# A change to a kernel

A Trainium2 kernel in raw Bass. Each change is traced through the code before it is run; then its result is given, and at the end why.

## The inputs

From the reference program:

~~~python
kernel_name = 'mk_conv_preact_d2_conv_nchw64_r2_66e8d2'
~~~

The reference program's inputs, by name, type and shape:

~~~text
x: float32 [16, 32, 64, 64]
L0_conv_w: float32 [32, 32, 3, 3]
L0_conv_b: float32 [32]
L0_conv_w_child: float32 [32, 32, 3, 3]
L0_conv_b_child: float32 [32]
L0_conv_gate: float32 [1]
L1_conv_dictionary: float32 [512, 256]
~~~

## The kernel

This version passes the check below. Parts that the changes do not touch are left out, as marked.

~~~python
import numpy as np
import concourse.bass as bass
import concourse.mybir as mybir
from contextlib import ExitStack
F32 = mybir.dt.float32
BF16 = mybir.dt.bfloat16
U32 = mybir.dt.uint32
ALU = mybir.AluOpType
ACT = mybir.ActivationFunctionType
AX = mybir.AxisListType
def build_program(nc, x_in, w_in, b_in, wc_in, bc_in, gate_in, dict_in, out):
    IMAGES, C, H, W = x_in.shape
    P = 128
    ATOM_DIM, ATOMS = dict_in.shape
    PATCH = 4
    GR = H // PATCH
    PIX = GR * W
    PAD_W = W + 2
    STEPS = 5
    IMG_R = 4
    ROUNDS = IMAGES // IMG_R
    TILES = 4
    CHUNKS = ATOMS // P
# ... lines 24 to 29 left out
    JUNK = 3
# ... lines 31 to 33 left out
    with ctx:
        def sb(name, shape, dt=F32):
            return ctx.enter_context(nc.sbuf_tensor(name, shape, dt))
# ... lines 37 to 42 stand in the diff
        iota = sb("iota", [P, ATOMS])
        iota_short = sb("iota_short", [P, ATOMS], BF16)
# ... lines 45 to 53 left out
        d_t = sb("d_t", [P, CHUNKS, PATCH, P])
# ... lines 55 to 58 left out
        xb = sb("xb", [P, 2, GR, PAD_W])
# ... lines 60 to 62 left out
        rows = [sb(f"rows{s}", [P, STEPS - 1, TILES, ATOMS]) for s in range(2)]
# ... lines 64 to 72 left out
        idx_u = [sb(f"idx_u{s}", [P, STEPS, TILES], U32) for s in range(2)]
# ... lines 74 to 82 left out
        rd = [sb(f"rd{s}", [P, TILES, STEPS]) for s in range(2)]
        c_neg = [sb(f"c_neg{s}", [P, TILES]) for s in range(2)]
# ... lines 85 to 94 stand in the diff
        xb_first = rows[0][:, :, :, :].rearrange("p j t n -> p (j t n)")[:, 0:2 * GR * PAD_W].rearrange(
            "p (m g w) -> p m g w", m=2, w=PAD_W)
# ... lines 97 to 103 stand in the diff
        unread_first = three_images(diag[1][:, :, :, :].rearrange("p t j n -> p (t j n)"))
        iota_i = junk[:, 0:2, :].rearrange("p a n -> p (a n)").bitcast(U32)
# ... lines 106 to 112 stand in the diff
        d_loaded = sem("d_loaded")
        pads_zero = sem("pads_zero")
# ... lines 115 to 129 left out
        xb_loaded = [sem(f"xb_loaded{m}") for m in range(2)]
# ... lines 131 to 139 left out
        conv_done = sem("conv_done")
# ... lines 141 to 150 left out
        rows_in = [[sem(f"rows_in{s}_{j}") for j in range(STEPS - 1)] for s in range(2)]
        dx_ready = [sem(f"dx_ready{s}") for s in range(2)]
# ... lines 153 to 160 stand in the diff
        y_done = sem("y_done")
        y_stored = sem("y_stored")
        dve_step = sem("dve_step")
        pool_step = sem("pool_step")
        block = ctx.enter_context(nc.Block())
        held = {eng: sem(f"held_{name}") for name, eng in (('pool', nc.gpsimd), ('pe', nc.tensor), ('act', nc.scalar), ('dve', nc.vector))}
        def b_part(f, m):
            return xb_first[:, m - 2] if isinstance(f, int) and f == 0 and m >= 2 else xb[:, m % 2]
# ... lines 169 to 173 left out
        def hold(eng, signal, value):
            eng.wait_ge(signal, value)
            eng.sem_inc(held[eng], 1)
        @block.sync
        def _(sp):
            def rows_of(image, q):
# ... lines 180 to 184 left out
            def load_a(n, m):
                src = source(n)
                for q in range(PATCH):
                    down = q // (PATCH - 1)
                    sp.dma_start(xa[channels(q), m, down:GR + down, 1:W + 1], rows_of(src, q)).then_inc(xa_loaded[m], 16)
            def load_b(n, part, loaded):
                src = source(n)
                for q in range(PATCH):
                    up = q // (PATCH - 1)
                    sp.dma_start(part[channels(q), 0:GR - up, 1:W + 1], rows_of(src, q + 1)).then_inc(loaded, 16)
            def for_all_groups(t):
                return t.rearrange("(a o) n -> a o n", a=1).to_broadcast([PATCH, C, t.shape[1]])
            sp.dma_start(gate[:, 0:1], gate_in.rearrange("(a b) -> a b", a=1).to_broadcast([P, 1])).then_inc(gate_loaded, 16)
            for i, (w_d, b_d) in enumerate([(w_in, b_in), (wc_in, bc_in)]):
                sp.dma_start(w_raw[:, i, :],
                             for_all_groups(w_d.rearrange("o i a b -> o (i a b)"))).then_inc(w_loaded, 16)
                sp.dma_start(b_raw[:, i:i + 1],
                             for_all_groups(b_d.rearrange("(o i) -> o i", i=1))).then_inc(w_loaded, 16)
            for m in range(IMG_R):
                load_a(m, m)
            load_b(0, b_part(0, 0), xb_loaded[0])
            d_view = dict_in.rearrange("(c r x) a -> r c (x a)", r=PATCH, x=PATCH)
            for q in range(PATCH):
# ... lines 208 to 241 stand in the diff
            with sp.Fori(1, ROUNDS - 2) as r:
# ... lines 243 to 250 stand in the diff
            n = 0
            def step(ins):
                nonlocal n
                n += 1
                ins.then_inc(pool_step, 1)
                pool.wait_ge(pool_step, n)
            step(nc.gpsimd.memset(ident[:, :], 0.0))
# ... lines 258 to 260 left out
            step(nc.gpsimd.iota(iota_i[:, :], pattern=[[1, ATOMS]], base=0, channel_multiplier=0))
            def put_ones(t, offset):
                step(nc.gpsimd.affine_select(out=t, in_=t, compare_op=ALU.not_equal, fill=1.0,
                                             base=-offset, pattern=[[1, t.shape[1]]], channel_multiplier=-1))
            put_ones(ident[:, :], 0)
            for q in range(1 - PATCH, PATCH):
                put_ones(same_channel[:, :], q * C)
# ... lines 268 to 274 stand in the diff
                    pool.indirect_dma_start(out=rows[s][:, k, t, :], out_offset=None, in_=gram_dram[:, :],
# ... lines 276 to 312 stand in the diff
            def x_sums(f):
                pe.wait_ge(x_stats, 2 * IMG_R * (f + 1))
                mm(conv_ps[:, 0, 0:2 * IMG_R], same_channel[:, :], sum_x[:, :, :].rearrange("p a m -> p (a m)"),
# ... lines 316 to 319 left out
            for c in range(PATCH):
                last = mm(back_ps[0][:, 0, :], ones, d_tmp[:, c, :], c == 0, c == PATCH - 1)
            last.then_inc(d_sq_ps, 1)
            def transpose_atoms():
                pe.wait_ge(d_ready, 1)
                for k in range(CHUNKS):
                    for c in range(PATCH):
                        last = nc.tensor.transpose(back_ps[k][:, c // 2, c % 2 * P:(c % 2 + 1) * P],
                                                   d_sb[:, c, k * P:(k + 1) * P], ident[:, :])
                last.then_inc(d_t_ps, 1)
            def gram_matrix():
                for k in range(CHUNKS):
                    for c in range(PATCH):
                        last = mm(h[1][:, 2 * k, :], d_sb[:, c, k * P:(k + 1) * P], d_sb[:, c, :], c == 0, c == PATCH - 1)
                last.then_inc(gram_ps, 1)
# ... lines 335 to 338 left out
            def conv(f, m):
# ... lines 340 to 344 left out
                for b in range(2):
                    if not (isinstance(f, int) and f == 0 and m == 0):
                        hold(pe, x1_done, 2 * n - 1 + b)
                    for i, kx in enumerate((0, 2, 1)):
                        wk = w_mid[:, m, :] if kx == 1 else w_taps[:, kx, :]
                        rows_ = slice(b * GR // 2, (b + 1) * GR // 2)
                        for half, src in enumerate((xa[:, m], b_part(f, m))):
                            part = slice(half * P // 2, (half + 1) * P // 2)
                            last = mm(conv_ps[part, b, :], wk[:, part], src[:, rows_, kx:kx + W], i == 0, i == 2, True)
                    last.then_inc(conv_done, 1)
            def correlate(f, s):
                pe.wait_ge(z_done, IMG_R * f + 2 * s + 2)
                if not (isinstance(f, int) and f == 0):
                    pe.wait_ge(h_read[s], STEPS * f)
                for t in range(TILES):
                    zt = z[:, 2 * s + t // 2, t % 2 * HALF:(t % 2 + 1) * HALF].rearrange("p (n c) -> p c n", c=PATCH)
                    for c in range(PATCH):
                        last = mm(h[s][:, t, :], zt[:, c, :], d_sb[:, c, :], t % 2 == 0 and c == 0, c == PATCH - 1, True)
                    if t % 2:
                        last.then_inc(h_ready[s], 1)
            def update(r, s, k):
                pe.wait_ge(rows_in[s][k], 16 * TILES * (r + 1))
                for t in range(TILES):
                    pe.wait_ge(diag_ready[s], TILES * (r * (STEPS - 1) + k) + t + 1)
                    for j in range(k + 1):
# ... lines 370 to 393 stand in the diff
                            res = x1[:, n, c:PIX:PATCH]
                        else:
# ... lines 396 to 405 stand in the diff
                conv(0, m)
# ... lines 407 to 409 left out
            correlate(0, 0)
            pe.wait_ge(gram_sb_done, 1)
            pe.wait_ge(d_t_done, 1)
            def body(r, front, behind):
                f = r + 1
                b = r - 1
# ... lines 416 to 431 stand in the diff
                if front:
                    conv(f, 2)
                update(r, 0, 2)
                if front:
                    conv(f, 3)
                update(r, 1, 2)
                if behind:
                    reconstruct(b, 1)
# ... lines 440 to 461 stand in the diff
            nc.scalar.activation(gate[:, 1:2], gate[:, 0:1], ACT.Sigmoid).then_inc(gate_done, 1)
            act.wait_ge(gate_done, 1)
            nc.scalar.activation(gate[:, 2:3], gate[:, 1:2], ACT.Sqrt)
            def x_statistics(f, m, unread=unread):
                hold(act, xa_loaded[m], 16 * PATCH * (f + 1))
                for i, func in enumerate((ACT.Copy, ACT.Square)):
# ... lines 468 to 475 left out
            def norm_x(f, m):
                if m == 0:
                    act.wait_ge(x_params, f + 1)
                act.wait_ge(xb_loaded[m % 2], 16 * PATCH * (2 * f + m // 2))
                bias, scale = gn[:, 0, 9, m:m + 1], gn[:, 0, 8, m:m + 1]
                for part in image_parts(f, m):
                    n_part = part.shape[0]
                    last = nc.scalar.activation(part, part, ACT.Identity, bias=bias[0:n_part], scale=scale[0:n_part])
                last.then_inc(x_normed, 1)
# ... lines 485 to 497 left out
            def norm_y(f, m):
# ... lines 499 to 501 left out
                nc.scalar.activation(z[:, m, :], image_of(x1, n), ACT.Identity,
                                     bias=gn[:, 1, 9, m:m + 1], scale=gn[:, 1, 8, m:m + 1]).then_inc(z_done, 1)
            def scores(r, s, k):
                for b in range(2):
                    act.wait_ge(h_ready[s], 2 * (STEPS * r + k) + b + 1)
                    if b == 0 and not (isinstance(r, int) and r == 0 and k == 0):
                        act.wait_ge(h_read[s], STEPS * r + k)
                    nc.scalar.activation(score[s][:, 2 * b:2 * b + 2, :], h[s][:, 2 * b:2 * b + 2, :], ACT.Abs
                                         ).then_inc(score_ready[s], 1)
            def diags(r, s, k):
                act.wait_ge(dx_ready[s], (STEPS - 1) * r + k + 1)
                if not (isinstance(r, int) and r == 0 and k == 0):
                    act.wait_ge(h_ready[s], 2 * (STEPS * r + k) + 2)
                for t in range(TILES):
# ... lines 516 to 530 stand in the diff
            for m in range(IMG_R):
# ... lines 532 to 536 left out
            act.wait_ge(xb_loaded[0], 16 * PATCH)
            for part in image_parts(0, 0)[1::2]:
                n_part = part.shape[0]
                last = nc.scalar.activation(part, part, ACT.Identity, bias=gn[0:n_part, 0, 9, 0:1],
                                            scale=gn[0:n_part, 0, 8, 0:1])
            last.then_inc(x_normed_act, 1)
# ... lines 543 to 552 left out
            for k in range(CHUNKS):
                last = nc.scalar.activation(d_t[:, k, :, :].rearrange("p c n -> p (c n)"),
                                            back_ps[k][:, :, :].rearrange("p a n -> p (a n)"), ACT.Copy)
            last.then_inc(d_t_done, 1)
            x_statistics(1, 1, unread_first)
            x_statistics(1, 2, unread_first)
            scores(0, 0, 0)
            x_statistics(1, 3, unread_first)
            def body(r, front, behind):
                f = r + 1
                b = r - 1
                if front and behind:
# ... lines 565 to 577 stand in the diff
                if front:
                    norm_x(f, 1)
# ... lines 580 to 592 stand in the diff
                if front:
                    out_conv(f, 1)
                scores(r, 1, 2)
                if front:
                    square_sum(f, 1)
                if front:
# ... lines 599 to 606 left out
                if front:
                    out_conv(f, 3)
                scores(r, 1, 3)
                if front:
                    square_sum(f, 3)
                if behind:
                    out_back(b, 1)
                diags(r, 0, 3)
# ... lines 615 to 645 stand in the diff
            n = 0
            def step(ins):
                nonlocal n
                n += 1
                ins.then_inc(dve_step, 1)
                return n
            def after(count):
                dve.wait_ge(dve_step, count)
            def sync():
                after(n)
# ... lines 656 to 660 left out
            for t in (xa, xb, xb_first):
# ... lines 662 to 666 left out
                step(v.memset(xa[0:3 * C, m, GR, :], 0.0))
# ... lines 668 to 673 stand in the diff
                step(v.memset(rank[:, c:c + 1], 1024.0 * (8 - c)))
# ... lines 675 to 690 left out
            def run(*parts):
                for _ in together(*parts):
                    pass
            def variance(f, which, sums, done):
                g = gn[:, which]
                dve.wait_ge(sums, f + 1)
                first = 1 - which
# ... lines 698 to 711 left out
                v.tensor_scalar(g[:, 4, :], g[:, 3, :], 0.0, GN_EPS, ALU.max, ALU.add).then_inc(done, 1)
            def norm_params(f, which, root_done, done):
# ... lines 714 to 728 left out
                c2 = step(v.tensor_scalar(g[:, 10, :], g[:, 1, :], b_eff[:, 0:1], None, ALU.add))
# ... lines 730 to 735 left out
                dve.sem_inc(done, 1)
                if which == 0:
# ... lines 738 to 742 left out
                    dve.sem_inc(w_mid_ready, 1)
            picked_g = [0, 0]
            picked_h = [0, 0]
            def all_picked(s):
                after(picked_h[s])
                dve.sem_inc(h_read[s], 1)
            def scan(r, s, k, other=iter(()), read=None):
                first = []
                for t in range(TILES):
                    if t % 2 == 0:
                        hold(dve, score_ready[s], 2 * (STEPS * r + k) + t // 2 + 1)
                    first.append(step(v.max(out=top[s][:, t, :], in_=score[s][:, t, :])))
                    if t == 0 and read is not None:
                        all_picked(read)
                    next(other, None)
                for t in range(TILES):
                    after(first[t])
                    step(v.max_index(out=top_i[s][:, t, :], in_max=top[s][:, t, :], in_values=score[s][:, t, :]))
                    next(other, None)
# ... lines 762 to 768 stand in the diff
                    c = step(v.tensor_copy(idx_u[s][:, 0, :], top_i[s][:, :, 0]))
                else:
                    by_rank = rank[:, :].rearrange("p (a c) -> p a c", a=1).to_broadcast([P, TILES, 8])
                    if k == 1:
                        old = idx_u[s][:, 0, :].rearrange("p (t a) -> p t a", a=1)
                        step(v.tensor_tensor(keep[s][:, :, :], top_i[s][:, :, :],
                                             old.to_broadcast([P, TILES, 8]), ALU.not_equal))
                        c = step(v.tensor_tensor(enc[s][:, :, :], top_i[s][:, :, :], by_rank, ALU.add))
                        next(other, None)
                    else:
                        i8 = top_i[s][:, :, :].rearrange("p t (c a) -> p t c a", a=1).to_broadcast([P, TILES, 8, k])
                        old = idx_u[s][:, 0:k, :].rearrange("p j (t a) -> p t a j", a=1).to_broadcast([P, TILES, 8, k])
                        c = step(v.tensor_tensor(free[s][:, :, :, 0:k], i8, old, ALU.not_equal))
                        step(v.tensor_tensor(enc[s][:, :, :], top_i[s][:, :, :], by_rank, ALU.add))
                        after(c)
                        c = step(v.tensor_reduce(keep[s][:, :, :], free[s][:, :, :, 0:k], AX.X, ALU.min))
                        next(other, None)
                    after(c)
                    c = step(v.tensor_tensor(enc[s][:, :, :], enc[s][:, :, :], keep[s][:, :, :], ALU.mult))
                    next(other, None)
                    after(c)
                    c = step(v.tensor_reduce(best[s][:, :], enc[s][:, :, :], AX.X, ALU.max))
                    next(other, None)
                    after(c)
                    c = step(v.tensor_scalar(idx_u[s][:, k, :], best[s][:, :], 1023, None, ALU.bitwise_and))
                    next(other, None)
                    next(other, None)
# ... lines 796 to 803 stand in the diff
                    after(junk_c[junk_n[0] % JUNK])
                place = junk[:, junk_n[0] % JUNK, :]
                if k < MASKED:
                    c = step(v.scalar_tensor_tensor(out=place, in0=iota[:, :], scalar=idx_u[s][:, k, t:t + 1],
                                                    in1=source, op0=ALU.is_equal, op1=ALU.mult, accum_out=dst))
                else:
                    c = step(v.scalar_tensor_tensor(out=place, in0=mask[:, t, :], scalar=1.0,
# ... lines 811 to 814 left out
            def extract(r, s, k, chain, other=iter(())):
# ... lines 816 to 820 left out
                for j in range(k):
                    if j == k - 1:
                        dve.wait_ge(rows_in[s][j], 16 * TILES * (r + 1))
                    for t in range(TILES):
# ... lines 825 to 827 left out
                        next(other, None)
                picked_g[s] = n
                for t in range(TILES):
                    pick(s, t, k, h[s][:, t, :], h_at[s][:, t:t + 1])
                    next(other, None)
                    if k > 0:
                        next(chain)
                picked_h[s] = n
                for _ in other:
                    pass
            def solve(r, s, k):
                T = TILES
                if k > 0:
                    after(picked_g[s])
                    g_b = g_at[s][:, :, 0:k].rearrange("p t (a j) -> p t a j", a=1).to_broadcast([P, T, k, k])
                    c = step(v.tensor_tensor(prod[s][:, :, 0:k, 0:k], n_inv[s][:, :, 0:k, 0:k], g_b, ALU.mult))
                    yield
                    after(c)
                    c = step(v.tensor_reduce(w_vec[s][:, :, 0:k], prod[s][:, :, 0:k, 0:k], AX.X, ALU.add))
                    yield
                    after(c)
# ... lines 849 to 853 left out
                    c2 = step(v.tensor_tensor(prod[s][:, :, 0:k, 0:k],
# ... lines 855 to 859 left out
                    c2 = step(v.tensor_reduce(n_inv[s][:, :, k, 0:k], prod[s][:, :, 0:k, 0:k], AX.X, ALU.add, negate=True))
# ... lines 861 to 871 left out
                yield
                after(c)
                c_b = c_neg[s][:, :].rearrange("p (t a) -> p t a", a=1).to_broadcast([P, T, k + 1])
                c = step(v.tensor_tensor(dx[s][:, :, 0:k + 1], n_inv[s][:, :, k, 0:k + 1], c_b, ALU.mult))
                yield
                after(c)
                if k < STEPS - 1:
# ... lines 879 to 897 stand in the diff
            dve.sem_inc(w_sum_ready, 1)
            dve.wait_ge(w_sum_ps, 1)
            step(v.tensor_scalar(w_scale[:, 0:2], conv_ps[:, 0, 0:2], 1.0 / (PATCH * C * C * TAPS), SCALE_EPS, ALU.mult, ALU.max))
            sync()
            step(v.tensor_scalar(w_scale[:, 2:4], w_scale[:, 0:2], 0.5, None, ALU.mult))
# ... lines 903 to 926 left out
                        step(v.tensor_copy(w_taps[part, :, p * C:(p + 1) * C], w_t[part, 3 * ky:3 * ky + 3, :]))
# ... lines 928 to 933 stand in the diff
                if m > 0:
                    dve.wait_ge(xb_loaded[m] if m < 2 else xb_first_loaded[m - 2], 16 * PATCH)
                for part in image_parts(0, m) if m > 0 else image_parts(0, 0)[0::2]:
                    n_part = part.shape[0]
                    c = step(v.tensor_scalar(part, part, gn[0:n_part, 0, 8, m:m + 1], gn[0:n_part, 0, 9, m:m + 1],
                                             ALU.mult, ALU.add))
                after(c)
                dve.sem_inc(x_normed, 1)
# ... lines 942 to 945 left out
            dve.sem_inc(d_nrm, 1)
# ... lines 947 to 961 left out
            dve.sem_inc(d_ready, 1)
            apply_norm_x(2)
            apply_norm_x(3)
            for m in DVE_SQUARES:
# ... lines 966 to 969 left out
                dve.sem_inc(y_stats, 1)
            run(variance(0, 1, y_stats_ps, y_var))
            run(norm_params(0, 1, y_root, y_params))
            for m in range(IMG_R):
# ... lines 974 to 976 left out
                dve.sem_inc(z_done, 1)
            dve.wait_ge(gram_ps, 1)
            for k in range(CHUNKS):
                step(v.tensor_copy(gram[:, k, :], h[1][:, 2 * k, :]))
            sync()
            for k in range(CHUNKS):
                step(v.scalar_tensor_tensor(out=gram[:, k, k * P:(k + 1) * P], in0=ident[:, :], scalar=DIAG_EPS,
# ... lines 984 to 997 stand in the diff
                        beside[2] = norm_params(f, 0, x_root, x_params)
                    if front and k == 3:
                        beside[3] = variance(f, 1, y_stats_ps, y_var)
                    if front and k == 4:
                        beside[0] = norm_params(f, 1, y_root, y_params)
                    if k:
# ... lines 1004 to 1039 stand in the diff
    import concourse.bacc as _bacc
    from concourse import mybir as _mybir
# ... lines 1042 to 1052 left out
~~~

## The check

Each version is built for the chip and then run in the instruction-level simulator with its race detector on. The run must end, and the outputs must be finite and agree with the reference within bounds. A version can fail by a data race, a semaphore race, a deadlock, NaN or inf, wrong values, a read of memory that it has not written, or a refusal by the build. The simulator fills memory that was never written with NaN and refuses most reads of bytes that still belong to an earlier tile.

## Change 1, to the kernel above

~~~diff
--- before.py
+++ after.py
@@ -37,6 +37,7 @@
         def sem(name):
             return ctx.enter_context(nc.semaphore(name))
         gram_dram = nc.dram_tensor("gram", [ATOMS, ATOMS], F32, kind="Internal").ap()
+        coef_dram = nc.dram_tensor("coef", [IMAGES * ATOMS * 2 * P, 1], F32, kind="Internal").ap()
         ident = sb("ident", [P, P])
         same_channel = sb("same_channel", [P, P])
         center = sb("center", [P, P])
@@ -85,10 +86,11 @@
         dx = [sb(f"dx{s}", [P, TILES, STEPS]) for s in range(2)]
         x_neg = [sb(f"x_neg{s}", [P, TILES, STEPS]) for s in range(2)]
         x_last = [sb(f"x_last{s}", [P, TILES, STEPS]) for s in range(2)]
-        idx_last = [sb(f"idx_last{s}", [P, TILES, STEPS]) for s in range(2)]
-        picked = sb("picked", [P, 2, 2, STEPS, ATOMS])
-        coef_t = sb("coef_t", [P, CHUNKS, 2 * P])
-        spare = picked[:, :, :, :, :].rearrange("p a b j n -> p (a b) (j n)")
+        idx_last = sb("idx_last", [P, TILES, STEPS])
+        place = [sb(f"place{s}", [P, TILES, STEPS], U32) for s in range(2)]
+        first_place = [sb(f"first_place{s}", [P, TILES]) for s in range(2)]
+        coef_t = [sb(f"coef_t{m}", [P, CHUNKS, 2 * P]) for m in range(IMG_R)]
+        spare = rows[1][:, :, :, :].rearrange("p j t n -> p j (t n)")
         w_raw = spare[:, 0, 0:2 * C * TAPS].rearrange("p (i n) -> p i n", i=2)
         w_tmp = spare[:, 1, 0:3 * C * TAPS].rearrange("p (i n) -> p i n", i=3)
         ones = diag[0][:, 0, 0, :]
@@ -97,7 +99,10 @@
         d_tmp = x1[:, IMAGES - 1, :].rearrange("p (c a) -> p c a", a=ATOMS)
         d_norm = x1[:, IMAGES - 2, :].rearrange("p (c a) -> p c a", a=ATOMS)
         w_t = spare[:, 2, 0:TAPS * C].rearrange("p (t c) -> p t c", c=C)
-        gram = coef_t[:, :, :]
+        gram = coef_t[0][:, :, :]
+        zeros = coef_t[1][:, :, :].rearrange("p k n -> p (k n)")
+        def picked(t, j):
+            return rows[0][:, j, t, :] if j < STEPS - 1 else z[:, 0, t * ATOMS:(t + 1) * ATOMS]
         def three_images(t):
             return t.bitcast(BF16)[:, 0:3 * (GR + 1) * W].rearrange("p (a g w) -> p a g w", a=3, w=W)
         unread = three_images(z[:, 0:2, :].rearrange("p m n -> p (m n)"))
@@ -106,7 +111,8 @@
         h = [ctx.enter_context(nc.psum_tensor(f"h{s}", [P, TILES, ATOMS], F32)) for s in range(2)]
         conv_ps = ctx.enter_context(nc.psum_tensor("conv_ps", [P, 2, HALF], F32))
         back_ps = [ctx.enter_context(nc.psum_tensor(f"back_ps{b}", [P, 2, 2 * P], F32)) for b in range(2)]
-        final_ps = conv_ps[:, 0, :].rearrange("p (k n) -> p k n", k=CHUNKS)
+        final_ps = [conv_ps[:, b, :].rearrange("p (k n) -> p k n", k=CHUNKS) for b in range(2)]
+        LAST_ORDER = (0, 2, 3, 1)
         const_done = sem("const_done")
         gate_loaded = sem("gate_loaded")
         w_loaded = sem("w_loaded")
@@ -153,8 +159,10 @@
         diag_ready = [sem(f"diag_ready{s}") for s in range(2)]
         h_read = [sem(f"h_read{s}") for s in range(2)]
         picked_ready = sem("picked_ready")
-        coef_ready = sem("coef_ready")
-        coef_ready_dve = sem("coef_ready_dve")
+        zeros_stored = sem("zeros_stored")
+        x_last_ready = [sem(f"x_last_ready{s}") for s in range(2)]
+        scattered = [sem(f"scattered{m}") for m in range(IMG_R)]
+        coef_loaded = [sem(f"coef_loaded{m}") for m in range(IMG_R)]
         coef_t_ps = sem("coef_t_ps")
         coef_t_done = sem("coef_t_done")
         recon_ps = sem("recon_ps")
@@ -208,34 +216,59 @@
                 sp.dma_start(d_sb[q * C:(q + 1) * C, :, :].rearrange("p x a -> p (x a)"), d_view[q]).then_inc(d_loaded, 16)
             for m in range(1, IMG_R):
                 load_b(m, b_part(0, m), xb_loaded[m] if m < 2 else xb_first_loaded[m - 2])
-            def loads_ahead(f, more=True):
-                for m in range(IMG_R):
-                    n = IMG_R * f + m
-                    if more or m + 2 < IMG_R:
-                        sp.wait_ge(conv_done, 2 * n + 2)
-                    if isinstance(f, int) and f == 0:
-                        if m < 2:
-                            load_b(n + IMG_R, xb[:, m], xb_loaded[m])
-                    elif more or m + 2 < IMG_R:
-                        load_b(n + 2, xb[:, m % 2], xb_loaded[m % 2])
-                    if more:
-                        load_a(n + IMG_R, m)
-            def store(r, m):
+            sp.wait_ge(pads_zero, 1)
+            sp.dma_start(coef_dram.rearrange("(i p n) a -> p i (n a)", p=P, n=CHUNKS * ATOMS),
+                         zeros.rearrange("p (a n) -> p a n", a=1).to_broadcast([P, IMAGES, CHUNKS * ATOMS])
+                         ).then_inc(zeros_stored, 16)
+            def load_ahead(f, m, more=True):
+                n = IMG_R * f + m
+                if more or m + 2 < IMG_R:
+                    sp.wait_ge(conv_done, 2 * n + 2)
+                if isinstance(f, int) and f == 0:
+                    if m < 2:
+                        load_b(n + IMG_R, xb[:, m], xb_loaded[m])
+                elif more or m + 2 < IMG_R:
+                    load_b(n + 2, xb[:, m % 2], xb_loaded[m % 2])
+                if more:
+                    load_a(n + IMG_R, m)
+            def load_coef(r, m):
                 n = IMG_R * r + m
-                sp.wait_ge(y_done, 2 * n + 4)
+                sp.wait_ge(scattered[m], 16 * 2 * STEPS * (r + 1))
+                if not (isinstance(r, int) and r == 0):
+                    sp.wait_ge(recon_ps, 2 * (n - IMG_R) + 2)
+                view = coef_dram.rearrange("(i k p n) a -> i p k (n a)", i=IMAGES, k=CHUNKS, p=P)
+                src = view[n] if isinstance(n, int) else view[bass.ds(n, 1)].rearrange("i p k n -> (i p) k n")
+                sp.dma_start(coef_t[m][:, :, :], src).then_inc(coef_loaded[m], 16)
+            def store(r, m, position=None):
+                n = IMG_R * r + m
+                sp.wait_ge(y_done, 2 * (n if position is None else IMG_R * r + position) + 4)
                 dst = out[n] if isinstance(n, int) else out[bass.ds(n, 1)].rearrange("a c r w -> (a c) r w")
                 src = x1[:, n, :] if isinstance(n, int) else x1[:, bass.ds(n, 1), :].rearrange("p a n -> p (a n)")
                 for q in range(PATCH):
                     sp.dma_start(rows_of(dst, q), src[channels(q)].rearrange("p (g w) -> p g w", w=W)).then_inc(y_stored, 16)
             def body(r, front, more, behind):
-                if behind:
-                    store(r - 1, 0)
-                if front:
-                    loads_ahead(r + 1, more)
-                if behind:
-                    for m in range(1, IMG_R):
-                        store(r - 1, m)
-            loads_ahead(0)
+                b = r - 1
+                if behind:
+                    load_coef(b, 0)
+                if front:
+                    load_ahead(r + 1, 0, more)
+                if behind:
+                    store(b, 0)
+                if front:
+                    load_ahead(r + 1, 1, more)
+                    load_ahead(r + 1, 2, more)
+                if behind:
+                    load_coef(b, 1)
+                if front:
+                    load_ahead(r + 1, 3, more)
+                if behind:
+                    store(b, 1)
+                    load_coef(b, 2)
+                    store(b, 2)
+                    load_coef(b, 3)
+                    store(b, 3)
+            for m in range(IMG_R):
+                load_ahead(0, m)
             sp.wait_ge(gram_sb_done, 1)
             sp.dma_start(gram_dram.rearrange("(k p) a -> p k a", p=P), gram[:, :, :]).then_inc(gram_stored, 16)
             body(0, True, True, False)
@@ -243,8 +276,10 @@
                 body(r, True, True, True)
             body(ROUNDS - 2, True, False, True)
             body(ROUNDS - 1, False, False, True)
-            for m in range(IMG_R):
-                store(ROUNDS - 1, m)
+            load_coef(ROUNDS - 1, 0)
+            load_coef(ROUNDS - 1, 1)
+            for position, m in enumerate(LAST_ORDER):
+                store(ROUNDS - 1, m, position)
             sp.wait_ge(y_stored, 16 * PATCH * IMAGES)
         @block.gpsimd
         def _(pool):
@@ -268,7 +303,12 @@
             put_ones(center[:, 0:P // 2], 0)
             put_ones(center[:, P // 2:P], -C)
             step(nc.gpsimd.tensor_copy(iota_short[:, :], iota_i[:, :]))
-            nc.gpsimd.tensor_copy(iota[:, :], iota_i[:, :]).then_inc(const_done, 1)
+            step(nc.gpsimd.tensor_copy(iota[:, :], iota_i[:, :]))
+            for s in range(2):
+                first_i = place[s][:, 0, 0:TILES]
+                step(nc.gpsimd.iota(first_i, pattern=[[0, TILES // 2], [P, 2]], base=0, channel_multiplier=1))
+                step(nc.gpsimd.tensor_copy(first_place[s][:, :], first_i))
+            pool.sem_inc(const_done, 1)
             def gather(r, s, k):
                 hold(pool, idx_ready[s], (STEPS - 1) * r + k + 1)
                 for t in range(TILES):
@@ -276,37 +316,48 @@
                                             in_offset=bass.IndirectOffsetOnAxis(ap=idx_u[s][:, k, t:t + 1], axis=0)
                                             ).then_inc(rows_in[s][k], 16)
             pool.wait_ge(gram_stored, 16)
-            pool_base = n
-            def sum_picked(r, m, tiles=(0, 1), left_out=0):
+            pool.wait_ge(zeros_stored, 16)
+            def scatter(r, m, steps=range(STEPS), tiles=(0, 1)):
+                hold(pool, x_last_ready[m // 2], r + 1)
                 for t in tiles:
-                    hold(pool, picked_ready, 2 * (IMG_R * r + m) + t + 1)
-                    for j in range(1, STEPS):
-                        last = nc.gpsimd.tensor_tensor(picked[:, m % 2, t, 0, :], picked[:, m % 2, t, 0, :],
-                                                       picked[:, m % 2, t, j, :], ALU.add)
-                        if j < STEPS - 1:
-                            count = pool_base + 2 * (STEPS - 2) * (IMG_R * r + m) + (STEPS - 2) * (t - left_out) + j
-                            last.then_inc(pool_step, 1)
-                            hold(pool, pool_step, count)
-                    last.then_inc(coef_ready, 1)
+                    tile = 2 * (m % 2) + t
+                    for j in steps:
+                        pool.indirect_dma_start(out=coef_dram[:, :],
+                                                out_offset=bass.IndirectOffsetOnAxis(
+                                                    ap=place[m // 2][:, tile, j:j + 1], axis=0),
+                                                in_=x_last[m // 2][:, tile, j:j + 1], in_offset=None
+                                                ).then_inc(scattered[m], 16)
             def body(r, behind):
-                for k in range(STEPS - 1):
-                    for s in range(2):
-                        gather(r, s, k)
-                        if behind and (s, k) in sums_after:
-                            sum_picked(r - 1, sums_after[s, k])
-                sum_picked(r, 0)
-            sums_after = {(1, 0): 1, (0, 2): 2, (0, 3): 3}
+                b = r - 1
+                gather(r, 0, 0)
+                gather(r, 1, 0)
+                gather(r, 0, 1)
+                if behind:
+                    scatter(b, 1, (0, 1), (0,))
+                gather(r, 1, 1)
+                if behind:
+                    scatter(b, 1, (2, 3, 4), (0,))
+                gather(r, 0, 2)
+                if behind:
+                    scatter(b, 1, range(STEPS), (1,))
+                gather(r, 1, 2)
+                if behind:
+                    scatter(b, 2, range(STEPS), (0,))
+                gather(r, 0, 3)
+                if behind:
+                    scatter(b, 2, range(STEPS), (1,))
+                gather(r, 1, 3)
+                if behind:
+                    scatter(b, 3)
+                scatter(r, 0)
             body(0, False)
             with pool.Fori(1, ROUNDS) as r:
                 body(r, True)
-            sum_picked(ROUNDS - 1, 1)
-            sum_picked(ROUNDS - 1, 2, (0,))
-            sum_picked(ROUNDS - 1, 3, (0,), 1)
+            scatter(ROUNDS - 1, 1)
         @block.tensor
         def _(pe):
             def mm(dst, lhs, rhs, start, stop, skip=False):
                 return nc.tensor.matmul(dst, lhs, rhs, start=start, stop=stop, skip_group_check=skip)
-            pe.sem_inc(coef_t_ps, 2)
             pe.wait_ge(const_done, 1)
             pe.wait_ge(w_sum_ready, 1)
             mm(conv_ps[:, 0, 0:2], ones, w_sum[:, :], True, True).then_inc(w_sum_ps, 1)
@@ -370,24 +421,21 @@
                         last = mm(h[s][:, t, :], diag[s][:, t, j, :], rows[s][:, j, t, :], False, j == k, True)
                     if t % 2:
                         last.then_inc(h_ready[s], 1)
-            def coef_transposes(r, m, dst=back_ps[0]):
+            def coef_sums(m):
+                dst = final_ps[m % 2]
+                for t in range(2):
+                    tile = 2 * (m % 2) + t
+                    pe.wait_ge(picked_ready, tile + 1)
+                    for k in range(CHUNKS):
+                        for j in range(STEPS):
+                            last = mm(dst[:, k, t * P:(t + 1) * P], picked(tile, j)[:, k * P:(k + 1) * P], ident[:, :],
+                                      t == 0 and k == 0 and j == 0, j == STEPS - 1, True)
+                last.then_inc(coef_t_ps, 1)
+            def reconstruct(r, m, position=None):
                 n = IMG_R * r + m
-                by_dve = m - 1 if dst is final_ps and m >= 2 else 0
-                pe.wait_ge(coef_ready, 2 * n + 2 - by_dve)
-                if by_dve:
-                    pe.wait_ge(coef_ready_dve, by_dve)
-                if dst is back_ps[0]:
-                    pe.wait_ge(y_done, 2 * n + 2)
-                for k in range(CHUNKS):
-                    for t in range(2):
-                        last = nc.tensor.transpose(dst[:, k, t * P:(t + 1) * P],
-                                                   picked[:, m % 2, t, 0, k * P:(k + 1) * P], ident[:, :])
-                last.then_inc(coef_t_ps, 1)
-            def reconstruct(r, m, final=False):
-                n = IMG_R * r + m
+                place_n = n if position is None else IMG_R * r + position
                 for q, half in enumerate((1, 0)):
-                    if final:
-                        pe.wait_ge(y_done, 2 * n + q + 1)
+                    pe.wait_ge(y_done, 2 * place_n + q + 1)
                     for c2 in range(2):
                         c = 2 * half + c2
                         if isinstance(n, int):
@@ -396,10 +444,13 @@
                             res = x1[:, bass.ds(n, 1), c:PIX:PATCH].rearrange("p a n -> p (a n)")
                         mm(back_ps[half][:, c2, :], ident[:, :], res, c2 == 0, False, True)
                     if q == 0:
-                        pe.wait_ge(coef_t_done, n + 1)
+                        if position is not None and m >= 2:
+                            pe.wait_ge(coef_t_done, m - 1)
+                        else:
+                            pe.wait_ge(coef_loaded[m], 16 * (r + 1))
                     for c2 in range(2):
                         for k in range(CHUNKS):
-                            last = mm(back_ps[half][:, c2, :], d_t[:, k, 2 * half + c2, :], coef_t[:, k, :], False,
+                            last = mm(back_ps[half][:, c2, :], d_t[:, k, 2 * half + c2, :], coef_t[m][:, k, :], False,
                                       k == CHUNKS - 1, True)
                     last.then_inc(recon_ps, 1)
             for m in range(IMG_R):
@@ -416,16 +467,13 @@
                 correlate(r, 1)
                 if front:
                     x_sums(f)
-                if behind:
-                    coef_transposes(b, 0)
-                    reconstruct(b, 0)
                 update(r, 0, 0)
                 update(r, 1, 0)
+                if behind:
+                    reconstruct(b, 0)
                 if front:
                     conv(f, 0)
                 update(r, 0, 1)
-                if behind:
-                    coef_transposes(b, 1)
                 if front:
                     conv(f, 1)
                 update(r, 1, 1)
@@ -440,22 +488,22 @@
                 if front:
                     y_sums(f)
                 update(r, 0, 3)
-                if behind:
-                    coef_transposes(b, 2)
+                update(r, 1, 3)
+                if behind:
                     reconstruct(b, 2)
-                update(r, 1, 3)
-                if behind:
-                    coef_transposes(b, 3)
+                if front:
+                    correlate(f, 0)
+                if behind:
                     reconstruct(b, 3)
-                if front:
-                    correlate(f, 0)
             body(0, True, False)
             with pe.Fori(1, ROUNDS - 1) as r:
                 body(r, True, True)
             body(ROUNDS - 1, False, True)
-            for m in range(IMG_R):
-                coef_transposes(ROUNDS - 1, m, final_ps)
-                reconstruct(ROUNDS - 1, m, True)
+            coef_sums(2)
+            reconstruct(ROUNDS - 1, 0, 0)
+            coef_sums(3)
+            for position, m in enumerate(LAST_ORDER[1:], 1):
+                reconstruct(ROUNDS - 1, m, position)
         @block.scalar
         def _(act):
             act.wait_ge(gate_loaded, 16)
@@ -516,15 +564,14 @@
                     for j in range(k + 1):
                         last = nc.scalar.activation(diag[s][:, t, j, :], ident[:, :], ACT.Copy, scale=dx[s][:, t, j:j + 1])
                     last.then_inc(diag_ready[s], 1)
-            def copy_coef(r, m, src=back_ps[0]):
-                n = IMG_R * r + m
-                act.wait_ge(coef_t_ps, n + 3)
-                nc.scalar.activation(coef_t[:, :, :], src[:, :, :], ACT.Copy, scale=-1.0).then_inc(coef_t_done, 1)
-            def out_back(r, m):
+            def copy_coef(m):
+                act.wait_ge(coef_t_ps, m - 1)
+                nc.scalar.activation(coef_t[m][:, :, :], final_ps[m % 2][:, :, :], ACT.Copy).then_inc(coef_t_done, 1)
+            def out_back(r, m, position=None):
                 n = IMG_R * r + m
                 dst = image_of(x1, n).rearrange("p (n c) -> p c n", c=PATCH)
                 for q, half in enumerate((1, 0)):
-                    hold(act, recon_ps, 2 * n + q + 1)
+                    hold(act, recon_ps, 2 * (n if position is None else IMG_R * r + position) + q + 1)
                     nc.scalar.activation(dst[:, 2 * half:2 * half + 2, :], back_ps[half][:, :, :], ACT.Copy).then_inc(y_done, 1)
             act.sem_inc(y_done, 2)
             act.wait_ge(pads_zero, 1)
@@ -565,13 +612,9 @@
                     for m in range(IMG_R):
                         x_statistics(f, m)
                 scores(r, 1, 0)
-                if behind:
-                    copy_coef(b, 0)
                 if front:
                     root(x_var, x_root, 0, f)
                 diags(r, 0, 0)
-                if behind:
-                    out_back(b, 0)
                 if front:
                     norm_x(f, 0)
                 scores(r, 0, 1)
@@ -580,13 +623,13 @@
                 diags(r, 1, 0)
                 scores(r, 1, 1)
                 diags(r, 0, 1)
+                if behind:
+                    out_back(b, 0)
                 if front:
                     out_conv(f, 0)
                 scores(r, 0, 2)
                 if front:
                     square_sum(f, 0)
-                if behind:
-                    copy_coef(b, 1)
                 if front:
                     norm_x(f, 2)
                 diags(r, 1, 1)
@@ -615,31 +658,28 @@
                 if front:
                     root(y_var, y_root, 1, f)
                 scores(r, 0, 4)
-                if behind:
-                    copy_coef(b, 2)
                 diags(r, 1, 3)
                 if front:
                     norm_y(f, 0)
                     norm_y(f, 1)
+                scores(r, 1, 4)
                 if behind:
                     out_back(b, 2)
-                scores(r, 1, 4)
-                if behind:
-                    copy_coef(b, 3)
                 if front:
                     norm_y(f, 2)
                     norm_y(f, 3)
+                    scores(f, 0, 0)
                 if behind:
                     out_back(b, 3)
-                if front:
-                    scores(f, 0, 0)
             body(0, True, False)
             with act.Fori(1, ROUNDS - 1) as r:
                 body(r, True, True)
             body(ROUNDS - 1, False, True)
-            for m in range(IMG_R):
-                copy_coef(ROUNDS - 1, m, final_ps)
-                out_back(ROUNDS - 1, m)
+            copy_coef(2)
+            out_back(ROUNDS - 1, 0, 0)
+            copy_coef(3)
+            for position, m in enumerate(LAST_ORDER[1:], 1):
+                out_back(ROUNDS - 1, m, position)
         @block.vector
         def _(dve):
             v = nc.vector
@@ -668,6 +708,7 @@
             for m in range(2):
                 step(v.memset(xb[3 * C:4 * C, m, GR - 1, :], 0.0))
                 step(v.memset(xb_first[3 * C:4 * C, m, GR - 1, :], 0.0))
+            step(v.memset(zeros, 0.0))
             sync()
             dve.sem_inc(pads_zero, 1)
             for c in range(8):
@@ -762,7 +803,7 @@
                     next(other, None)
                 for _ in other:
                     pass
-            def select(r, s, k, other=iter(())):
+            def select(r, s, k, other=iter(()), on_chip=False):
                 sync()
                 if k == 0:
                     step(v.memset(x_neg[s][:, :, 1:STEPS], 0.0))
@@ -796,8 +837,17 @@
                 after(c)
                 if k < STEPS - 1:
                     dve.sem_inc(idx_ready[s], 1)
+                elif on_chip:
+                    step(v.tensor_copy(idx_last[:, :, :], idx_u[s][:, :, :].rearrange("p j t -> p t j")))
                 else:
-                    step(v.tensor_copy(idx_last[s][:, :, :], idx_u[s][:, :, :].rearrange("p j t -> p t j")))
+                    if not (isinstance(r, int) and r == 0):
+                        for m in (2 * s, 2 * s + 1):
+                            hold(dve, scattered[m], 16 * 2 * STEPS * r)
+                    first = first_place[s][:, :].rearrange("p (t a) -> p t a", a=1).to_broadcast([P, TILES, STEPS])
+                    c = step(v.scalar_tensor_tensor(out=place[s][:, :, :], in0=idx_u[s][:, :, :].rearrange("p j t -> p t j"),
+                                                    scalar=float(2 * P), in1=first, op0=ALU.mult, op1=ALU.add))
+                    after(c)
+                    step(v.tensor_scalar(first_place[s][:, :], first_place[s][:, :], float(IMG_R * ATOMS * 2 * P), None, ALU.add))
             junk_n = [0]
             def pick(s, t, k, source, dst):
                 if junk_n[0] >= JUNK:
@@ -879,19 +929,19 @@
                     dve.sem_inc(dx_ready[s], 1)
                 if k == 0:
                     step(v.tensor_copy(x_neg[s][:, :, 0], dx[s][:, :, 0]))
+                elif k < STEPS - 1:
+                    step(v.tensor_tensor(x_neg[s][:, :, 0:k + 1], x_neg[s][:, :, 0:k + 1], dx[s][:, :, 0:k + 1], ALU.add))
                 else:
-                    total = x_neg[s] if k < STEPS - 1 else x_last[s]
-                    step(v.tensor_tensor(total[:, :, 0:k + 1], x_neg[s][:, :, 0:k + 1], dx[s][:, :, 0:k + 1], ALU.add))
-            def scatter(r, m):
-                hold(dve, coef_t_ps, IMG_R * r + m + 1)
-                for t in range(2):
-                    tile = 2 * (m % 2) + t
-                    for j in range(STEPS):
-                        c = step(v.tensor_scalar(picked[:, m % 2, t, j, :], iota[:, :], idx_last[m // 2][:, tile, j:j + 1],
-                                                 x_last[m // 2][:, tile, j:j + 1], ALU.is_equal, ALU.mult))
-                        yield
-                    after(c)
-                    dve.sem_inc(picked_ready, 1)
+                    c = step(v.scalar_tensor_tensor(out=x_last[s][:, :, :], in0=x_neg[s][:, :, :], scalar=-1.0,
+                                                    in1=dx[s][:, :, :], op0=ALU.mult, op1=ALU.subtract))
+                    after(c)
+                    dve.sem_inc(x_last_ready[s], 1)
+            def spread(t):
+                for j in range(STEPS):
+                    c = step(v.tensor_scalar(picked(t, j), iota[:, :], idx_last[:, t, j:j + 1], x_last[1][:, t, j:j + 1],
+                                             ALU.is_equal, ALU.mult))
+                after(c)
+                dve.sem_inc(picked_ready, 1)
             dve.wait_ge(w_loaded, 16 * 4)
             step(v.tensor_reduce(w_sum[:, :], w_raw[:, :, :], AX.X, ALU.add, apply_absolute_value=True))
             sync()
@@ -928,6 +978,9 @@
             sync()
             dve.sem_inc(w_ready, 1)
             dve.wait_ge(const_done, 1)
+            for m in range(1, IMG_R):
+                half = first_place[m // 2][:, 2 * (m % 2):2 * (m % 2) + 2]
+                step(v.tensor_scalar(half, half, float(m * ATOMS * 2 * P), None, ALU.add))
             run(variance(0, 0, x_stats_ps, x_var))
             run(norm_params(0, 0, x_root, x_params))
             def apply_norm_x(m):
@@ -984,14 +1037,13 @@
                                             in1=gram[:, k, k * P:(k + 1) * P], op0=ALU.mult, op1=ALU.add))
             sync()
             dve.sem_inc(gram_sb_done, 1)
-            def body(r, front, behind):
+            def body(r, front):
                 f = r + 1
                 restart()
                 junk_n[0] = 0
                 nothing = iter(())
                 chain = [nothing, nothing]
                 for k in range(STEPS):
-                    rows_of = scatter(r - 1, k + 1) if behind and k in (1, 2) else nothing
                     beside = [nothing] * 4
                     if front and k == 0:
                         beside[1] = variance(f, 0, x_stats_ps, x_var)
@@ -1004,36 +1056,22 @@
                         scan(r, 0, k, together(chain[1], beside[0]), 1)
                     else:
                         scan(r, 0, k)
-                    select(r, 0, k, rows_of)
+                    select(r, 0, k)
                     chain[0] = solve(r, 0, k)
                     extract(r, 0, k, chain[0], beside[1])
                     scan(r, 1, k, together(chain[0], beside[2]), 0)
-                    if k == STEPS - 1:
-                        rows_of = scatter(r, 0)
-                    select(r, 1, k, rows_of)
-                    if not front and k == STEPS - 1:
-                        run(rows_of)
-                        run(scatter(r, 1))
-                    if k < STEPS - 1:
-                        run(rows_of)
+                    select(r, 1, k, on_chip=not front)
                     chain[1] = solve(r, 1, k)
                     extract(r, 1, k, chain[1], beside[3])
                 all_picked(1)
-                run(chain[1], rows_of)
-                if front:
-                    run(scatter(r, 1))
-            body(0, True, False)
+                run(chain[1])
+            body(0, True)
             with dve.Fori(1, ROUNDS - 1) as r:
-                body(r, True, True)
-            body(ROUNDS - 1, False, True)
-            sync()
-            for m in range(2, IMG_R):
-                run(scatter(ROUNDS - 1, m))
-                for j in range(1, STEPS):
-                    c = step(v.tensor_tensor(picked[:, m % 2, 1, 0, :], picked[:, m % 2, 1, 0, :],
-                                             picked[:, m % 2, 1, j, :], ALU.add))
-                    after(c)
-                dve.sem_inc(coef_ready_dve, 1)
+                body(r, True)
+            body(ROUNDS - 1, False)
+            sync()
+            for t in range(TILES):
+                spread(t)
 _INS = ['x', 'L0_conv_w', 'L0_conv_b', 'L0_conv_w_child', 'L0_conv_b_child', 'L0_conv_gate', 'L1_conv_dictionary']
 def kernel(**inputs):
     import numpy as _np
~~~

### Trace

1. Hunks in order.
- `coef_dram`: new internal DRAM tensor.
- `picked` buffer removed; new `place`, `first_place`, four `coef_t`; `spare` moves to `rows[1]`.
- `gram` = `coef_t[0]`, `zeros` = `coef_t[1]`; `picked(t, j)` aliases `rows[0]` and `z[:, 0]`.
- `final_ps`: two banks of `conv_ps`; `LAST_ORDER`.
- Semaphores `zeros_stored`, `x_last_ready`, `scattered`, `coef_loaded`.
- SP: zero fill, `load_coef`, reordered body, tail.
- Pool: iota for `first_place`; indirect `scatter` replaces `sum_picked`.
- PE: `coef_sums`, new waits in `reconstruct`, `correlate(f, 0)` moved before `reconstruct(b, 3)`.
- ACT: `copy_coef` only in the tail; `out_back` moved.
- DVE: `zeros` memset, `place` computation, `x_last` sign, `spread`.

2. Shapes. `1023` and `h[1][:, 2*k, :]` with TILES 4, together with `gram` as [P, CHUNKS, 2P], give ATOMS 256 and CHUNKS 2. The zero fill views `coef_dram` as i×128×512 = 65536 per image, which equals ATOMS·2P. Space: `picked` (20 KiB) goes, and three extra `coef_t` (6 KiB) arrive. `spare` rows hold 1024 floats; with C = 128/4 = 32 and 9 taps, `3*C*TAPS` = 864 fits.

3. Indices. The iota writes 4 values into `place[s][:, 0, 0:4]`: p + {0, 128, 0, 128}. DVE adds m·65536 to the columns of image m. So `place` = idx·256 + t·128 + p + n·65536, and `load_coef` reads (k p n) as atom·256 + column. These agree. The values are exact in fp32 while IMAGES ≤ 256. Within one DMA the p term makes the indices unique, which the Trainium skill's "DMA: Bandwidth & Descriptors" requires. The advance of IMG_R·65536 per round sits behind `after(c)`. The first adds at `first_place` are followed by many `sync()` calls.

4. Sign. `x_last` = −`x_neg` − `dx`, and `scale=-1.0` is dropped from `copy_coef`. The net value is unchanged on both paths.

5. `on_chip=not front` is passed for every k, but it is only tested after `if k < STEPS - 1`. In the last round `place[1]` is not computed, and Pool never scatters images 2 and 3 of that round: the loop's last trip does `scatter(b, 1..3)` and `scatter(r, 0)`, and the tail does `scatter(ROUNDS-1, 1)`. Each image gets 10 DMAs, 160 counts, as `16*2*STEPS` expects.

6. Reuse of `place[s]` and `x_last[s]`. At k = 4 of round r, DVE holds for `scattered[2s]`, `scattered[2s+1]` ≥ 160r. For s = 0, image 1 of r−1 finishes after `gather(r,0,2)`, well before. For s = 1, image 3 is issued after `gather(r,1,3)`, which needs only `idx_ready[1]` from k = 3, so no cycle arises.

7. Last round, s = 1: the branch `elif on_chip` skips those holds. Yet `solve(R-1, 1, 4)` still writes `x_last[1]`, while Pool's `scatter(b, 2)` and `scatter(b, 3)` read `x_last[1]` as DMA source with b = R−2. What orders DVE's write behind those reads?
- DVE waits `rows_in[1][3]` in `extract(r,1,4)`. That gather is issued before `scatter(b, 3)`, so it says nothing of it. It is issued after `scatter(b, 2)`, but DMA completion is not in issue order.
- Through PE: `h_ready[1]` for k = 4 comes from `update(r,1,3)`. `reconstruct(b, 2)` and `reconstruct(b, 3)`, which wait `coef_loaded[2]` and `coef_loaded[3]` and so `scattered`, come after `update(r,1,3)` in the new order.
- Through ACT: `scores(r, 1, 4)` now stands before `out_back(b, 2)` and `out_back(b, 3)`.
- The holds in `select(r, 0, 4)` cover only `scattered[0]` and `scattered[1]`.

No printed wait joins `scattered[2]` or `scattered[3]` ≥ 160(R−1) to this write. It is a write-after-read on `x_last[1]` with no ordering, and it is present on every schedule.

8. Scatter writes. The `out` operand is the whole of `coef_dram`, and many scatters are in flight together, beside `load_coef` reads of other images. The addressed elements are disjoint: images differ, and the selected atoms differ across j by the `keep` logic. Whether the detector tracks the addressed elements or the whole pattern, the Trainium skill does not say. The zero fill is ordered by `pool.wait_ge(zeros_stored, 16)`.

9. `coef_t[m]` reuse. `load_coef` waits `recon_ps ≥ 2(n−4)+2`, which is the end of reconstruct n−4. In round 0:
- `coef_t[0]` was read by the gram store; `scattered[0]` follows Pool's `gram_stored` wait.
- `coef_t[1]` was read by the zero fill; it follows `zeros_stored` in the same way.

In the tail, `copy_coef(2)` follows `coef_sums(2)`, which is behind `reconstruct(b, 2)` and `reconstruct(b, 3)` on PE, and matmuls complete in order.

10. `back_ps` wait. `y_done` starts at 2, and image n−1 ends at 2n+2. The wait 2n+q+1 covers image n−2 fully, plus the same half of n−1 (q = 0 gives half 1, q = 1 gives half 0). The banks match. The setup readers `d_t_done` are waited before the body.

11. Deadlock in steady state.
- `load_coef(b,0)` needs `scatter(b,0)`, which needs `x_last_ready[0]`, raised while `chain[0]` runs in DVE round b.
- `store(b,0)` waits `y_done ≥ 2n+4`, that is `out_back(b,0)`. It comes after `load_ahead(f,0)`, which needs `conv(f,0)`; PE places that after `reconstruct(b,0)`, already fed.
- `load_coef(b,1)` follows `load_ahead(f,2)`, which needs `conv(f,2)`. That conv precedes `reconstruct(b,1)`. The `xb` part for image 2 is loaded by `load_ahead(f,0)`, and for image 3 by `load_ahead(f,1)`, which follows `store(b,0)`; ACT reaches `out_back(b,0)` before `out_conv(f,0)`.
- `load_coef(b,3)` follows `store(b,2)`, hence `out_back(b,2)`, which ACT issues before `out_back(b,3)`.

No cycle appears in these.

12. Tail aliases. `spread` writes `rows[0]` and `z[:, 0]`. PE's last read of `rows[0]` is `update(r,0,3)`, ordered through `score_ready[0]`. `z[:, 0]` was read by `correlate(R-1, 0)`. `unread` also aliases `z`, but in the body it is used only when `front` holds. `coef_t_ps` counts 1 and 2 for m = 2 and 3, and the waits `m - 1` match. In `coef_sums` a single `start` clears the bank's bits, and the four column groups are disjoint, the idiom that the Trainium skill's "PSUM — Partial Sum Buffer" allows. ACT reads bank 0 while PE writes bank 1.

13. `spare` in `rows[1]`: DVE's weight preparation precedes `idx_ready[1]`, which gates the first gather into it. Most of its reading lines are left out.

14. Weighing. Counts, indices and signs agree, and no wait cycle was found. The fault that the printed lines show is step 7: the last-round write of `x_last[1]` is unordered against the scatter DMAs of round R−2. Pool issues them directly after `gather(r,1,3)`, so they probably finish first and the values stay right, but no semaphore states the order. The whole-tensor scatter operand of step 8 could only add a report of the same kind. The forecast is a data race.

Verdict before the run: it fails with a data race (chance of passing: 22 in 100).

### Result

The version failed with a data race.

~~~text
RaceCondition: Single-core race (core 0)
WRITE(x_last1) without proper synchronization with prior op READ(x_last1) that updates scattered3 to 336, but this WRITE only waited on scattered3 >= 320. The prior op is SDMA packets on SWDGE queue 0 (qPoolDynamic) engines 0,1,2,3,4,5,6,7,8,9,10,11,12,13,14,15 (#238 on engine 0).
Prior Instruction I-745 :  PL DMACopy out=[dt.float32@coef_set:[[1, 1048576], [1, 1]]] in=[dt.float32@x_last1_set+10:[[20, 128], [1, 1]], dt.uint32@place1_set+10:[[20, 128], [1, 1]], R[Pool_last_index_743]] queue=qPoolDynamic mode=Copy oob_is_err=True cce_op=AluOpType.bypass single_packet=False ant_dge_precooked=False  update:S[scattered3]+=16
Current Instruction I-5835 : DVE TensorScalarPtr wait:S[dve_step]>=370 out=[dt.float32@x_last1_set:[[20, 128], [1, 20]]] in=[dt.float32@x_neg1_set:[[20, 128], [1, 20]], -1, dt.float32@dx1_set:[[20, 128], [1, 20]]] op0=AluOpType.mult reverse0=False op1=AluOpType.subtract reverse1=False apply_transpose=False is_tensor_scalar_addr=False is_scalar_tensor_tensor=True is_tensor_tensor_scan=False negate_second_output=False  update:S[dve_step]++1
~~~

## Trying a fix

Step 7 found this fault. The message's current instruction writes all of `x_last1`; its prior one reads `x_last1_set+10` for image 3, raising `scattered3` to 336, while 320 is the hold made in round 2. The repair must wait for `scattered[2]` and `scattered[3]` in the `on_chip` branch.

~~~diff
--- before.py
+++ after.py
@@ -839,4 +839,6 @@
                     dve.sem_inc(idx_ready[s], 1)
                 elif on_chip:
+                    for m in (2 * s, 2 * s + 1):
+                        hold(dve, scattered[m], 16 * 2 * STEPS * r)
                     step(v.tensor_copy(idx_last[:, :, :], idx_u[s][:, :, :].rearrange("p j t -> p t j")))
                 else:
~~~

With 16 images and r = 3, both holds ask for 480, the full count after three rounds, before `solve` writes `x_last[1]`. Pool can reach it: `scatter(b, 3)` follows `gather(r, 1, 3)`, whose index DVE gave at k = 3. Nothing increments these two semaphores later, so no new semaphore race is expected. The tail had not run yet and may hide a second fault, though its counts and aliases agree when recounted. Chance of passing: 86 in 100.

The patched version passed the check.

The run confirms the added order: `select(3, 1, 4)` waits for both `scattered` counts of 480 before `x_last[1]` is rewritten, and the tail showed no second fault; it was not run on a chip. The patch cures the fault and keeps the whole change. It gives up an overlap: `extract(3, 1, 4)` now also starts behind round 2's scatters, where holds in `solve`, just before the write, would do. The try's "must wait for `scattered[2]` and `scattered[3]` in the `on_chip` branch" claimed too much: the place is not forced, and the message shows only the wait for `scattered[3]` to be needed.

## Why change 1 failed

The rule behind the message: a DVE write must be ordered after a prior DMA's read of the same bytes, by a wait for that DMA's completion count or for something that comes after the read. Before the change only DVE itself read `x_last`, in its own `scatter`, so DVE's queue and its `dve_step` waits were enough. The change made Pool's DMAs the readers, and put the holds on `scattered` in the `else` branch alone, which `on_chip` skips for `s` = 1 in the last round.

A chip is exposed too: by the Trainium skill's "DMA: Bandwidth & Descriptors", a kernel orders itself against a DMA by its completion semaphore, so a late scatter could store round 3's coefficients for an image of round 2 (not run).

The trace in hindsight. The forecast was right. Step 7 decided it.

Step 7 overreached on `scatter(b, 2)`: "DMA completion is not in issue order" is true, but does not by itself leave that scatter's reads unordered. Within one ring a later packet's write comes after an earlier packet's read, and by the same page all 16 engines post the count of a DMA issued from Pool, so `rows_in[1][3]` likely covers image 2; the message names only `scattered3`. Step 14's "issues them directly after `gather(r,1,3)`" holds for image 3 alone; image 2's scatters are issued before that gather.

Step 8's doubt is settled for the checker: the patched version leaves the whole-tensor scatter operand alone and passes. Step 2 assumed 9 taps; step 13 rested on left-out lines.

To carry over. When a flag skips a branch that holds semaphore waits, list every buffer those waits protected and check whether code on that path still writes one of them while earlier DMAs may still read it.
